# A change to a kernel

A Trainium2 kernel in raw Bass. Each change is traced through the code before it is run; then its result is given, and at the end why.

## The inputs

From the reference program:

~~~python
kernel_name = 'mk_prb_d4_jaxref_r8_b40d29'
~~~

The reference program's inputs, by name, type and shape:

~~~text
L0_attn_x: float32 [16, 256, 128]
L0_attn_Wq: float32 [128, 128]
L0_attn_bq: float32 [128]
L0_attn_Wk: float32 [128, 128]
L0_attn_bk: float32 [128]
L0_attn_Wv: float32 [128, 128]
L0_attn_bv: float32 [128]
L0_attn_Wo: float32 [128, 128]
L0_attn_bo: float32 [128]
L0_ffn_weight: float32 [128, 128]
L0_ffn_alpha: float32 [1]
L0_ffn_bias: float32 [128]
L1_attn_norm_scale: float32 [128]
L1_attn_wq: float32 [128, 16, 64]
L1_attn_wk: float32 [128, 16, 64]
L1_attn_wv: float32 [128, 16, 64]
L1_attn_w_out: float32 [16, 64, 128]
L1_attn_b_out: float32 [128]
L1_ffn_gate_w: float32 [128, 8]
L1_ffn_gate_b: float32 [8]
L1_ffn_w1: float32 [8, 128, 512]
L1_ffn_w3: float32 [8, 128, 512]
L1_ffn_w2: float32 [8, 512, 128]
L2_attn_w_qkv: float32 [384, 128]
L2_attn_w_out: float32 [128, 128]
L2_ffn_Wr: float32 [128, 8]
L2_ffn_br: float32 [8]
L2_ffn_ln_g: float32 [128]
L2_ffn_ln_b: float32 [128]
L2_ffn_W1: float32 [8, 128, 512]
L2_ffn_b1: float32 [8, 512]
L2_ffn_W2: float32 [8, 512, 128]
L2_ffn_b2: float32 [8, 128]
L3_attn_W_kv_down: float32 [128, 128]
L3_attn_W_k_up: float32 [128, 128]
L3_attn_W_v_up: float32 [128, 128]
L3_attn_W_q: float32 [128, 128]
L3_attn_W_q_rope: float32 [128, 32]
L3_attn_W_k_rope: float32 [128, 32]
L3_attn_W_o: float32 [128, 128]
L3_ffn_gate_w: float32 [128, 8]
L3_ffn_gate_b: float32 [8]
L3_ffn_w1: float32 [8, 128, 512]
L3_ffn_b1: float32 [8, 512]
L3_ffn_w2: float32 [8, 512, 128]
L3_ffn_b2: float32 [8, 128]
L3_ffn_ws1: float32 [128, 512]
L3_ffn_bs1: float32 [512]
L3_ffn_ws2: float32 [512, 128]
L3_ffn_bs2: float32 [128]
~~~

## The kernel

This version passes the check below. Parts that the changes do not touch are left out, as marked.

~~~python
from contextlib import ExitStack
import numpy as np
import concourse.bass as bass
from concourse import mybir
ALU = mybir.AluOpType
ACT = mybir.ActivationFunctionType
AX = mybir.AxisListType
F32 = mybir.dt.float32
BF16 = mybir.dt.bfloat16
HALF = mybir.dt.float16
I32 = mybir.dt.int32
P = 128
SEQ = 256
CHUNK = 512
TILES = CHUNK // P
TOKENS = 16 * SEQ
ALL = TOKENS // P
NCH = TOKENS // CHUNK
HEADS = 16
# ... lines 20 to 23 left out
HD1 = 64
ROPE = 32
STEPS = 16
VW = HD1 + 2
LINE = 384
# ... lines 29 to 33 left out
SCALE1 = HD1 ** -0.5
# ... lines 35 to 54 left out
        self.sem, self.per, self.base, total = sem, per, {}, 0
# ... lines 56 to 60 left out
    def wait(self, eng, stage, i, k=0):
# ... lines 62 to 92 left out
def build_program(nc, A, out):
    ctx = ExitStack()
    with ctx:
        def sb(name, shape, dt=F32):
            return ctx.enter_context(nc.sbuf_tensor(name, shape, dt))
        def bank(name):
            return ctx.enter_context(nc.psum_tensor(name, [P, CHUNK], F32))
# ... lines 100 to 108 left out
        head_rows = nc.dram_tensor("head_rows", [2, HEADS, 3, 8, CHUNK], HALF).ap()
# ... lines 110 to 112 left out
        ident = sb("ident", [P, P])
        ident16 = sb("ident16", [P, P], BF16)
        mask16 = sb("mask16", [P, P], BF16)
        before = sb("before", [P, P])
        head_pick = sb("head_pick", [P, 4])
        pick16 = sb("pick16", [E, E * P], HALF)
# ... lines 119 to 123 left out
        cos_t = sb("cos_t", [P, SEQ])
        sin_t = sb("sin_t", [P, SEQ])
# ... lines 126 to 134 left out
        b2 = sb("b2", [E, 2, 2, P], HALF)
        wm = sb("wm", [P, 2, 3, PIECES * P], HALF)
        wm2 = sb("wm2", [P, 2, 2, PIECES * P], HALF)
        experts = {1: wm, 2: wm2, 3: wm}
        region = sb("region", [P, 4096])
        w1 = wm2[:, :, 0, :]
        W1Q, W1K, W1V, W1O = 0, 1024, 2048, 3072
        w3d = region[:, 0:128]
        w3k = region[:, 128:256]
        w3v = region[:, 256:384]
        w3q = region[:, 384:512]
        w3o = region[:, 512:640]
        w3qr = region[:, 640:672]
        w3kr = region[:, 672:704]
        ws1 = region[:, 1024:1536]
        ws2 = region[:, 1536:2048].rearrange("p (n d) -> p n d", n=FB)
        bs2_row = region[0:1, 2560:2560 + P]
        rope_w = region[:, 2048:2560].rearrange("p (n r c) -> p n r c", n=4, r=4)
        stats8 = sb("stats8", [P, TILES, 8])
        stats, mv4 = stats8[:, :, 0:6], stats8[:, :, 6:8]
        mv = sb("mv", [P, ALL, 2])
        rstd = sb("rstd", [P, 4, ALL])
        sc = sb("sc", [P, 9, ALL])
        gate_w = sb("gate_w", [P, 2, ALL])
        slot_no = sb("slot_no", [P, 2, ALL], I32)
        cnt = sb("cnt", [P, 4, E])
        tile_e = sb("tile_e", [P, 2, MOST])
        tile_ei = sb("tile_ei", [1, MOST], I32)
        dest_no = sb("dest_no", [P, 4], I32)
        dest_f = sb("dest_f", [P, 4])
        xnT = sb("xnT", [P, CHUNK])
        v1 = sb("v1", [P, TILES, HEADS * HD1])
        qT = sb("qT", [P, 4, CHUNK])
        kT = sb("kT", [P, 2, CHUNK])
        tmp = sb("tmp", [P, 2, CHUNK])
        prob = sb("prob", [P, 3, CHUNK])
        probT = sb("probT", [P, 2, CHUNK])
        nmax = sb("nmax", [P, 4, 2])
        psum_row = sb("psum_row", [P, 4, 2])
        rrow = sb("rrow", [P, 4, 2])
        b1_row = sb("b1_row", [P, P])
# ... lines 176 to 181 stand in the diff
        xn = tmp[:, 0, :].rearrange("p (t d) -> p t d", t=TILES)
        w0 = qT[:, 2, :].rearrange("p (n d) -> p n d", n=4)
        w0f = kT[:, 1, 0:P]
        prob_flat = prob[:, :, :].rearrange("p a c -> p (a c)")
        tern = prob_flat[:, 0:3 * P].rearrange("p (n d) -> p n d", n=3)
        mask32 = prob_flat[:, 3 * P:4 * P]
        rows = v1[0:ROWS, 0, 0:P]
        head_sum = prob_flat[:, 4 * P:5 * P]
        blank = prob_flat[:, 5 * P:5 * P + 4 * ROW].rearrange("p (t c) -> p t c", t=4)
        pick32 = probT[0:E, :, :].rearrange("p a c -> p (a c)").rearrange("p (e d) -> p e d", e=E)
        b2_32 = oT[0:E, 1, 0:2 * P].rearrange("p (n d) -> p n d", n=2)
        w2raw = v1[:, 1, 0:4 * P].rearrange("p (n i) -> p n i", n=4)
        lg = qT[:, :, :].rearrange("p a (b t e) -> p (a b) t e", b=2, e=E)
        flat1 = v1[:, :, :].rearrange("p t c -> p (t c)")
        hids = [flat1[:, c * CHUNK:(c + 2) * CHUNK].rearrange("p (h c) -> p h c", h=2) for c in (0, 5)]
        hb = flat1[:, 2 * CHUNK:4 * CHUNK].bitcast(HALF).rearrange("p (h n c) -> p h n c", h=2, n=2)
        x32 = flat1[:, 4 * CHUNK:5 * CHUNK].rearrange("p (b c) -> p b c", b=2)
        xb = kT[:, 0, :].bitcast(HALF).rearrange("p (b n c) -> p b n c", b=2, n=2)
        xg = prob_flat[:, 0:4 * ROW].rearrange("p (b t c) -> p b t c", b=2, t=2)
        xg_b = [prob_flat[:, 2 * ROW * b:2 * ROW * (b + 1)]
                .rearrange("p (t c) -> p t c", t=2) for b in range(2)]
        y_sb = probT[:, 0, :].rearrange("p (b t d) -> p b t d", b=2, t=2)
        x16 = [a.bitcast(HALF).rearrange("p (n c) -> p n c", n=2) for a in (xnT[:, :], tmp[:, 1, :])]
        q16 = qT[:, 0:2, :].rearrange("p a c -> p (a c)").bitcast(HALF).rearrange("p (b n c) -> p b n c", b=2, n=2)
        k16 = kT[:, :, :].rearrange("p a c -> p (a c)").bitcast(HALF).rearrange("p (b n c) -> p b n c", b=2, n=2)
# ... lines 207 to 213 stand in the diff
        p16_2 = flat1[:, 4 * LINE:8 * LINE].bitcast(HALF).rearrange("p (b n c) -> p b n c", b=2, n=2)
        N_P16 = 4
        parts = flat1[:, 8 * LINE:8 * LINE + 2 * CHUNK].bitcast(HALF).rearrange("p (n c) -> p n c", n=4)
        rot = prob[:, 0:2, :]
        rotated = prob[:, 2, :]
        shared_h = flat1[:, 0:4 * CHUNK].rearrange("p (n c) -> p n c", n=4)
        cT3 = oT[:, 1, :]
        k_stack = kT[:, :, :].rearrange("p a c -> p (a c)").bitcast(HALF).rearrange("p (g c) -> p g c", g=4)
        nm_rows = xnT[0:4, 0:SEQ].bitcast(HALF).rearrange("p (b c) -> p b c", b=2)
        nm_own = nm16[:, :, :].rearrange("p b (q a h) -> p b a q h", a=2, h=2)
        o_tok, oT2 = tmp[:, 1, :], tmp[:, 0, :]
        kept = {}
        for layer, free in ((2, wm), (3, wm2)):
            far = free[:, 0, :, :].rearrange("p n c -> p (n c)")
            near = free[:, 1, :, :].rearrange("p n c -> p (n c)")
            n_v = TILES * 2 * HEADS * VW2
            kept[layer] = {
                "xT": far[:, 0:2 * ALL * P].bitcast(F32).rearrange("p (i c) -> p i c", i=NCH),
                "v": [near[:, b * n_v:(b + 1) * n_v].rearrange("p (t n h c) -> p t n h c", t=TILES, n=2, h=HEADS)
                      for b in range(2)],
                "q": [near[:, 2 * n_v + b * CHUNK:2 * n_v + (b + 1) * CHUNK] for b in range(2)],
                "k": [near[:, 2 * n_v + (2 + b) * CHUNK:2 * n_v + (3 + b) * CHUNK] for b in range(2)],
                "p": [p16_2[:, b, :, :] for b in range(2)]
                + [near[:, at:at + 4 * LINE].rearrange("p (n c) -> p n c", n=2)
                   for at in (2 * n_v + 4 * CHUNK, 2 * n_v + 4 * CHUNK + 4 * LINE)]}
        def stack4(a):
            return a.rearrange("p (j c) -> p j c", j=4)
        far_stacks = load2[:, :].bitcast(HALF)
        near_stacks = qT[:, :, :].rearrange("p a c -> p (a c)").bitcast(HALF)
        tail_stack = stack4(region[:, 3072:4096].bitcast(HALF))
        head_q = {2: [stack4(near_stacks[:, 0:2048]), stack4(near_stacks[:, 2048:4096]), tail_stack,
                      stack4(prob_flat[:, 0:1024].bitcast(HALF))],
                  3: [stack4(far_stacks[:, 0:2048]), stack4(far_stacks[:, 4096:6144]), stack4(near_stacks[:, 0:2048]),
                      stack4(kT[:, :, :].rearrange("p a c -> p (a c)").bitcast(HALF))]}
# ... lines 248 to 252 left out
        mo = [bank("mo0"), bank("mo1")]
        pt = bank("pt")
        ob = bank("ob")
        duo = ctx.enter_context(nc.psum_tensor("duo", [P, 2, CHUNK], F32))
        trio = [mo[0], mo[1], pt]
        sco = [duo[:, 0, :], duo[:, 1, :]]
        shared_up_bank = [mo[0], mo[1], ob, sco[0]]
# ... lines 260 to 305 left out
        k_made = event("k_made", A1=8)
# ... lines 307 to 309 left out
        v_ones = sem("v_ones")
        v_ones2 = sem("v_ones2")
        max_full = event("max_full", A=2 * STEPS)
        diag_made = event("diag_made", A1=STEPS)
# ... lines 314 to 407 left out
        CONSTS = [(ident[:, :], "ident"), (mask32, "causal"), (head_sum, "head_sum"),
# ... lines 409 to 415 left out
        def _(sp):
# ... lines 417 to 432 left out
            for n, name in enumerate(("L1_ffn_gate_b", "L2_ffn_br", "L3_ffn_gate_b")):
                load(rb[:, n, :], A[name].rearrange("(a p) -> a p", a=1).broadcast_to([P, E]), const_in)
# ... lines 435 to 439 left out
            load(alpha, A["L0_ffn_alpha"].rearrange("(a p) -> a p", a=1).broadcast_to([P, 1]), att_in[0])
# ... lines 441 to 450 left out
            load(region[:, W1Q:W1Q + 1024], A["L1_attn_wq"].rearrange("d h e -> d (h e)"), att_in[1])
            load(region[:, W1K:W1K + 1024], A["L1_attn_wk"].rearrange("d h e -> d (h e)"), att_in[1])
            load(region[:, W1V:W1V + 1024], A["L1_attn_wv"].rearrange("d h e -> d (h e)"), att_in[1])
            load(region[:, W1O:W1O + 1024].rearrange("p (j d) -> p j d", j=8), A["L1_attn_w_out"].rearrange("h e d -> (h e) d").rearrange("(j p) d -> p j d", p=P), att_in[1])
            load(b1_row[0:1, :], A["L1_attn_b_out"].rearrange("(a p) -> a p", a=1), att_in[1])
            sp.wait_ge(const_in, 16 * N_CONST)
            for l in TOP:
                dst = slot_rows[l].rearrange("(t p) c -> p t c", p=P)
                for t in range(4):
                    n = len(range(t, SLOT_TILES[l] * SLOTS // P, 4))
                    sp.dma_start(dst[:, t:SLOT_TILES[l] * SLOTS // P:4, :],
                                 blank[:, t:t + 1, :].broadcast_to([P, n, ROW])).then_inc(blank_sent, 16)
            def feed_attention(layer):
# ... lines 464 to 470 left out
                def put_rows(n, kind):
# ... lines 472 to 475 left out
                    for b, plane in enumerate(planes[kind]):
                        sp.dma_start(head_rows[kind][:, b, :, :], parts[:, plane, :]).then_inc(rows_put[kind], 16)
                def load_heads(n, g, kind):
                    if n:
                        s_full.wait(sp, stage, n - 1, 8 * g + 7)
                    if layer == 3:
                        proj_read_v.wait(sp, stage, n, rope_made[kind])
                        sp.dma_start((head_q[3], head_k3)[kind][g][0:HEAD0, :, :],
                                     rope[kind][0:HEAD0, :].rearrange("p (o c) -> p o c", o=1)
                                     .broadcast_to([HEAD0, 4, CHUNK])).then_inc(stack_in[g], 16)
                    sp.wait_ge(rows_put[kind], put_count(layer, n + 1))
                    own = head_rows[kind][4 * g:4 * g + 4]
                    if layer == 3:
                        sp.dma_start((head_q[3], head_k3)[kind][g][HEAD0:HEAD0 + OWN_ROWS, :, :],
                                     own.rearrange("j b e c -> (b e) j c")).then_inc(stack_in[g], 16)
                    elif kind:
                        sp.dma_start(k_stack[0:4 * OWN_ROWS, g, :], own.rearrange("j b e c -> (j b e) c"))\
                            .then_inc(stack_in[g], 16)
                    else:
                        for j in range(4):
                            sp.dma_start(head_q[2][g][OWN_ROWS * j:OWN_ROWS * (j + 1), j, :],
                                         own[j].rearrange("b e c -> (b e) c")).then_inc(stack_in[g], 16)
                def send_rows(i, e):
                    g, b = e // 2, e % 2
                    nm_turned.wait(sp, stage, i, e)
                    own = slice(SEQ * b, SEQ * (b + 1))
                    row = MAX_ROW[layer]
                    sp.dma_start(head_q[layer][g][row:row + 1, :, own], nm_rows[:, b, :]).then_inc(nm_in[b], 16)
# ... lines 504 to 532 left out
            def feed_experts(layer):
                sp.wait_ge(rows_sent[layer], 16 * ALL * TOP[layer])
                stage_closed(sp, f"A{layer}")
                def step(s, half, b, first):
# ... lines 537 to 542 left out
            def feed_combine(layer):
# ... lines 544 to 546 left out
                def step(c, half, b, first):
                    if not first:
                        x_made.wait(sp, f"C{layer}", c - 2)
                    for j in range(TOP[layer]):
                        sp.dma_start(qT[:, 2 * b + j, :].rearrange("p (t d) -> p t d", t=TILES),
                                     results[layer][bass.ds(c * CHUNK + TOKENS * j, CHUNK), :]
# ... lines 553 to 578 left out
        def _(pool):
            pool.memset(pow_half[:, :], -0.5).then_inc(setup_g, 1)
            pool.wait_ge(setup_g, 1)
            def norms(layer):
# ... lines 583 to 590 left out
                link(pool.tensor_scalar(rstd[:, 0, :], mv[:, :, 1], LN_EPS, None, ALU.add))
                last = pool.tensor_tensor(rstd[:, 1, :], rstd[:, 0, :], pow_half[:, :], ALU.pow)
                if layer in (1, 2):
                    link(last)
                    link(pool.tensor_tensor(rstd[:, 2, :], rstd[:, 1, :], rstd[:, 1, :], ALU.mult))
                    link(pool.tensor_tensor(rstd[:, 0, :], rstd[:, 2, :], mv[:, :, 1], ALU.mult))
                    link(pool.tensor_scalar(rstd[:, 2, :], rstd[:, 0, :], RMS_EPS if layer == 1 else LN_EPS,
                                            None, ALU.add))
                    link(pool.tensor_tensor(rstd[:, 0, :], rstd[:, 2, :], pow_half[:, :], ALU.pow))
                    last = pool.tensor_tensor(rstd[:, 3, :], rstd[:, 1, :], rstd[:, 0, :], ALU.mult)
# ... lines 601 to 606 left out
            def attention(layer):
# ... lines 608 to 621 left out
                for i in range(NCH):
                    for p in range(STEPS):
                        if layer == 1:
                            if p + 1 < STEPS or i < NCH - 1:
                                step1(diag_made, pool, i, p + 1)
# ... lines 627 to 635 left out
            def send_results(layer):
                def step(s, half, b, first):
# ... lines 638 to 666 left out
        def _(act):
# ... lines 668 to 676 left out
            copy(w2t[:, :, :], mo[0][:, :].rearrange("p (n i) -> p n i", n=4)).then_inc(setup_a, 1)
# ... lines 678 to 707 left out
            copy(w1[:, 0, :], region[:, :]).then_inc(w1_high, 1)
# ... lines 709 to 741 left out
            def experts_act(layer):
# ... lines 743 to 763 left out
                def step(s, half, b, first):
# ... lines 765 to 768 left out
                    for h in range(2):
# ... lines 770 to 784 left out
                        if h == 0:
                            if not (start or (isinstance(s, int) and s == 1)):
                                y_sent_before(act, b, half)
# ... lines 788 to 804 left out
                def y_sent_before(eng, b, half):
                    results_sent(eng, layer, b, half - 1)
# ... lines 807 to 815 left out
            def attention(layer):
# ... lines 817 to 848 left out
                def exps(i, p, h):
# ... lines 850 to 853 left out
                    own = slice(LINE * h, LINE * (h + 1))
                    act.activation(p32_2[:, p % 2, own], src, ACT.Exp)
                    act.activation(kept[layer]["p"][p % N_P16][:, 0, own], src, ACT.Exp).then_inc(p_high.sem, 1)
# ... lines 857 to 899 left out
            def v_evac(i, j):
                v_full.wait(act, "A1", i, j)
                copy(v16[:, j % 2, :, 0, :, 0:HD1], misc[:, :].rearrange("p (t h c) -> p t h c", t=TILES, h=2))\
                    .then_inc(v_high.sem, 1)
            def exps(i, p, h):
                s_full.wait(act, "A1", i, 2 * p + h)
                step1(p_low, act, i, 2 * (p - 1) + h)
                act.activation(p32[:, h, :], mo[h][:, :], ACT.Exp)
                act.activation(p16[:, p % 2, h, 0, :], mo[h][:, :], ACT.Exp).then_inc(p_high.sem, 1)
# ... lines 909 to 960 left out
        def _(pe):
            def mm(dst, lhsT, rhs, start, stop):
                return pe.matmul(dst, lhsT, rhs, start=start, stop=stop)
            def mm3(dst, left, right, start, stop):
                mm(dst, left(0), right(0), start, False)
                mm(dst, left(1), right(0), False, False)
                return mm(dst, left(0), right(1), False, stop)
            pe.wait_ge(const_in, 16 * N_CONST)
            pe.transpose(misc[:, 0:ROWS], rows[:, :], ident[0:ROWS, 0:ROWS]).then_inc(setup_pe, 1)
            pe.wait_ge(setup_a, 2)
            pe.wait_ge(setup_v, 1)
            mm(misc[:, 0:1], ones[:, :], tsum[:, 0:1], True, True).then_inc(setup_pe, 1)
            pe.wait_ge(att_in[0], 16 * N_ATT[0])
            for n in range(4):
                ins = pe.transpose(mo[0][:, n * P:(n + 1) * P], w2raw[:, n, :], ident[:, :])
            ins.then_inc(setup_pe, 1)
            pe.wait_ge(setup_v, 6)
            pe.transpose(misc[:, 0:P], tern[:, 2, :], ident[:, :]).then_inc(setup_pe, 1)
# ... lines 979 to 983 left out
            def turn_x(stage, i, dst=misc):
                xn_made.wait(pe, stage, i, 3)
                for t in range(TILES):
                    ins = pe.transpose(dst[:, t * P:(t + 1) * P], xn[:, t, :], ident[:, :])
                ins.then_inc(xn_turned.sem, 1)
            def finish(stage, i):
                yT_made.wait(pe, stage, i, 0)
                for t in range(TILES):
                    ins = pe.transpose(misc[:, t * P:(t + 1) * P], yT[:, t * P:(t + 1) * P], ident[:, :])
                ins.then_inc(y_turned.sem, 1)
            def shared_up(c, n):
                if c:
                    sh_act.wait(pe, "S3", c - 1, n)
                mm(shared_up_bank[n][:, :], ws1[:, n * P:(n + 1) * P], turned_rows_of(3, c), True, True)\
                    .then_inc(sh_up.sem, 1)
            def shared_down(c, n):
                dst = shared_out[c % 2]
                if n == 0:
                    if c >= 2:
                        sh_added.wait(pe, "S3", c - 2)
                    for t in range(TILES):
                        mm(dst[:, P * t:P * (t + 1)], ones[0:1, :], bs2_row, t == 0, False)
                sh_act.wait(pe, "S3", c, n)
                for t in range(TILES):
                    ins = mm(dst[:, P * t:P * (t + 1)], shared_h[:, n, P * t:P * (t + 1)], ws2[:, n, :], False,
                             n == FB - 1 and t == TILES - 1)
                ins.then_inc(sh_down.sem, 1)
            def router(layer):
# ... lines 1012 to 1021 left out
                def turn_chunk(i, first):
# ... lines 1023 to 1025 left out
                    for t in range(TILES):
                        ins = pe.transpose(pt[:, t * P:(t + 1) * P], xn[:, t, :], ident[:, :])
                    ins.then_inc(xn_turned.sem, 1)
                def logits(i):
                    xT_made.wait(pe, stage, i)
                    for t in range(TILES):
                        ins = mm(misc[:, bass.ds(i * (TILES * E) + t * E, E)], tile_of(layer, i, t),
# ... lines 1033 to 1048 left out
                mm(misc[:, 0:ALL * E], before[:, :], chosen, True, True)
                mm(misc[:, ALL * E:2 * ALL * E], ones[:, :], chosen, True, True).then_inc(ranks_full.sem, 1)
# ... lines 1051 to 1059 left out
            def experts_pe(layer):
# ... lines 1061 to 1066 left out
                def turn_rows(s, b, half, start):
                    pe.wait_ge(xg_in[b], half * 16 + 16 * (1 + parity_tiles(layer, b)))
                    if not start:
                        xl_made.wait(pe, stage, s - 2, xl_last)
                    for t in range(2):
                        ins = pe.transpose(pt[:, SLOTS * b + P * t:SLOTS * b + P * (t + 1)], xg_b[b][:, t, 0:P],
                                           ident[:, :])
                    ins.then_inc(xg_turned.sem, 1)
                def up(s, b, h, e, start):
                    if h == 0:
                        xl_made.wait(pe, stage, s, xl_last)
                    for n, bank_, full in ((0, sco[h], up_full), (1, mo[h], gate_full))[:2 if layer == 1 else 1]:
# ... lines 1079 to 1089 left out
                def down(s, b, h, e, start):
# ... lines 1091 to 1094 left out
                    for t in range(2):
                        y = dst[:, P * t:P * (t + 1)]
                        if h == 0 and layer > 1:
                            for hl in range(2):
                                mm(y, pick16[:, bass.ds(e * P, P)], b2[:, layer - 2, hl, :], t == 0 and hl == 0, False)
# ... lines 1100 to 1108 left out
                def step(s, half, b, e_before, e, load_next):
# ... lines 1110 to 1112 left out
                    for h in range(2):
# ... lines 1114 to 1118 left out
                        if h == 0 and not end:
                            turn_rows(s + 1, 1 - b, half + b, start)
                    return e_next
                def run(s, half, count):
                    e_before, e = None if isinstance(s, int) and s == 0 else expert(s - 1), expert(s)
                    for k in range(count):
                        e_before, e = e, step(s + k, half + k // 2, k % 2, e_before, e, k < count - 1)
# ... lines 1126 to 1134 left out
            def attention(layer):
# ... lines 1136 to 1141 left out
                def project(dst, w, src):
                    mm(dst[:, :], w, src, True, True).then_inc(proj_full.sem, 1)
                def rope(dst, n, src):
                    project(dst, rope_w[:, n, :, :].rearrange("p r c -> p (r c)"), src)
                def values(i, dst, w, src):
                    for t in range(TILES):
                        ins = mm(dst[:, t * P:(t + 1) * P], src(t), w, t == 0, t == TILES - 1)
# ... lines 1149 to 1187 left out
                def twice(a):
                    return a.rearrange("p (o c) -> p o c", o=1).broadcast_to([P, 2, P])
# ... lines 1190 to 1192 left out
                nm_bank = [misc[0:4, 0:P], misc[0:4, P:SEQ]] if layer == 2 else                     [duo[0:4, 0, LINE:CHUNK], duo[0:4, 1, LINE:CHUNK]]
                def turn_maxima(i, e):
# ... lines 1195 to 1197 left out
                    for qt in range(2):
                        ins = mm(nm_bank[qt], nm16[:, e % 2, 4 * qt:4 * qt + 4], ident_h[:, :], True, True)
                    ins.then_inc(nm_full.sem, 1)
                def maxima(i, p):
# ... lines 1202 to 1207 left out
                    q0, k0 = SEQ * b, SEQ * b
                    for qt in range(2):
                        for h in range(2):
                            q, k = rows_of(g, jj, h, MAX_ROW[layer])
                            mm(duo[:, h, P * qt:P + SEQ * qt], q[:, q0 + P * qt:q0 + P * qt + P], k[:, k0:k0 + P + P * qt],
                               qt == 0, False)
                    for h in range(2):
                        mm(own_tiles(duo[:, h, 0:LINE]), ident16[:, :], twice(mask16[:, :]), False, True)\
                            .then_inc(max_full.sem, 1)
                def scores(i, p):
# ... lines 1218 to 1220 left out
                    q0, k0 = SEQ * b, SEQ * b
                    for kt in range(2):
                        for h in range(2):
# ... lines 1224 to 1227 left out
                            mm(trio[u % 3][:, SEQ * kt:SEQ + P * kt], k[:, k0 + P * kt:k0 + P * kt + P],
                               q[:, q0 + P * kt:q0 + SEQ], kt == 0, False)
                    for h in range(2):
                        mm(own_tiles(trio[(2 * p + h) % 3][:, 0:LINE]), mask16[:, :], twice(ident16[:, :]), False, True)\
                            .then_inc(s_full.sem, 1)
                def average(i, parity, p):
# ... lines 1234 to 1237 left out
                    for h in range(2):
                        for qt in range(2):
                            at = SLOT * (8 * h + 4 * jj + 2 * b + qt)
                            for kt in range(qt + 1):
                                for pl, vl in ((0, 0), (1, 0), (0, 1)):
                                    c = LINE * h + P * (qt + kt)
                                    ins = mm(ob[:, at:at + SLOT], after["p"][p % N_P16][:, pl, c:c + P],
# ... lines 1245 to 1247 left out
                def turn_o(i):
# ... lines 1249 to 1253 left out
                    for t in range(TILES):
                        ins = pe.transpose(acc[:, t * P:(t + 1) * P], o_tok[:, t * P:(t + 1) * P], ident[:, :])
                    ins.then_inc(o_turned.sem, 1)
                def out_proj(i):
# ... lines 1258 to 1260 left out
                    for t in range(TILES):
                        ins = mm(acc[:, P * t:P * (t + 1)], oT2[:, P * t:P * (t + 1)], w2t[:, 3, :] if layer == 2 else w3o,
# ... lines 1263 to 1282 left out
                        if more:
                            prepare(i + 1, p)
                    if not more:
                        average(i, parity, STEPS - 2)
                        average(i, parity, STEPS - 1)
                        turn_o(i)
                        out_proj(i)
                for p in PREPARE:
                    prepare(0, p)
                for p in range(-LEAD[layer], 0):
                    at = rows_ahead(layer, p, True)
                    if at:
                        turn_maxima(*at)
                    maxima(*ahead(layer, p, True))
                for i in range(NCH):
                    chunk(i, i % 2, i < NCH - 1)
            with pe.Fori(0, NCH) as i:
                turn_x("L0", i)
                xT_made.wait(pe, "L0", i, 0)
                for n, dst in enumerate((sco[0], sco[1], pt)):
                    mm(dst[:, :], w0[:, n, :], xnT[:, :], True, True).then_inc(proj_full.sem, 1)
                mm(acc[:, :], w0f, xnT[:, :], True, False)
                proj_read_a.wait(pe, "L0", i, 3)
                mm(ob[:, :], head_sum, qT[:, 1, :], True, True).then_inc(proj_full.sem, 1)
                proj_read_v.wait(pe, "L0", i, 1)
                mm(acc[:, :], w0[:, 3, :], oT[:, 0, :], False, True).then_inc(acc_full.sem, 1)
                finish("L0", i)
            pe.sem_inc(done["pe"], 1)
            router(1)
# ... lines 1312 to 1318 stand in the diff
                    ins = pe.transpose(ob[:, t * P:(t + 1) * P], xn[:, t, :], ident[:, :])
                ins.then_inc(xn_turned.sem, 1)
            def q_proj(i, j, parity):
                if j == 0:
                    xT_low.wait(pe, "A1", i)
                step1(v_made, pe, i, j - 1)
                mm3(misc[:, :], w1_block(W1Q, j), lambda hl: x16[parity][:, hl, :], True, True).then_inc(q_full.sem, 1)
            def k_proj(i, j, parity):
                step1(oT_made, pe, i, j - 3)
                mm3(ob[:, :], w1_block(W1K, j), lambda hl: x16[parity][:, hl, :], True, True).then_inc(k_full.sem, 1)
            def v_proj(i, j, parity):
                q_made.wait(pe, "A1", i, j)
                for t in range(TILES):
                    ins = mm3(misc[:, t * P:(t + 1) * P], lambda hl: x16[parity][:, hl, t * P:(t + 1) * P],
                              w1_block(W1V, j), t == 0, t == TILES - 1)
                ins.then_inc(v_full.sem, 1)
            def head_rows(h):
                return slice(HD1 * h, HD1 * (h + 1))
            def maxima(i, p):
                j, b = p // 2, p % 2
                if b == 0:
                    q_high.wait(pe, "A1", i, j)
                    k_high.wait(pe, "A1", i, j)
                for qt in range(2):
                    for h in range(2):
                        step1(nmax_made, pe, i, 2 * (p - 1) + h)
                        r, q0 = head_rows(h), SEQ * b + P * qt
                        ins = mm(sco[h][:, SEQ * qt:SEQ * (qt + 1)], q16[r, j % 2, 0, q0:q0 + P],
                                 k16[r, j % 2, 0, SEQ * b:SEQ * (b + 1)], True, True)
                        if qt:
                            ins.then_inc(max_full.sem, 1)
            def scores(i, p):
                j, b = p // 2, p % 2
                diag_made.wait(pe, "A1", i, p)
                if b == 0:
                    q_made.wait(pe, "A1", i, j)
# ... lines 1355 to 1362 stand in the diff
                            r, k0 = head_rows(h), SEQ * b + P * kt
                            end = ql == 1 and kt == 1
                            ins = mm(mo[h][:, SEQ * kt:SEQ * (kt + 1)], k16[r, j % 2, kl, k0:k0 + P],
                                     q16[r, j % 2, ql, SEQ * b:SEQ * (b + 1)], False, end)
                            if end:
                                ins.then_inc(s_full.sem, 1)
            def average(i, p):
                j, b = p // 2, p % 2
                if b == 0:
                    v_made.wait(pe, "A1", i, j)
                step1(o_made, pe, i, p - 1)
                for h in range(2):
                    p_low.wait(pe, "A1", i, 2 * p + h)
                    for qt in range(2):
                        at = (2 * h + qt) * VW
                        for kt in range(2):
                            for pl, vl in ((0, 0), (1, 0), (0, 1)):
                                k0 = SEQ * kt + P * qt
                                ins = mm(pt[:, at:at + HD1 + 1], p16[:, p % 2, h, pl, k0:k0 + P],
                                         v16[:, j % 2, 2 * b + kt, vl, h, 0:HD1 + 1],
                                         (h, qt, kt, pl, vl) == (0, 0, 0, 0, 0), (h, qt, kt, vl) == (1, 1, 1, 1))
                ins.then_inc(av_full.sem, 1)
            def turn_o(i, j):
                o_made.wait(pe, "A1", i, 2 * j + 1)
                step1(k_made, pe, i, j + 2) if not (isinstance(i, int) and i == NCH - 1 and j + 2 >= 8) else None
                for t in range(TILES):
                    ins = pe.transpose(ob[:, t * P:(t + 1) * P], o_tok1[:, j % 2, t, :], ident[:, :])
                ins.then_inc(o_turned.sem, 1)
            def out_proj(i, j):
                oT_made.wait(pe, "A1", i, j)
                if j == 0:
                    step1(x_made, pe, i, -1)
                    for t in range(TILES):
                        mm(acc[:, P * t:P * (t + 1)], ones[0:1, :], b1_row[0:1, :], t == 0, False)
                for t in range(TILES):
                    ins = mm(acc[:, P * t:P * (t + 1)], oT[:, j % 2, P * t:P * (t + 1)],
                             region[:, W1O + P * j:W1O + P * (j + 1)], False, j == 7 and t == TILES - 1)
# ... lines 1400 to 1465 left out
        def _(dve):
# ... lines 1467 to 1469 left out
            dve.tensor_scalar(tsum[:, 2:3], tsum[:, 1:2], 0.7 / (P * P), None, ALU.mult).then_inc(setup_v, 1)
            dve.tensor_scalar(tsum[:, 3:4], tsum[:, 1:2], -0.7 / (P * P), None, ALU.mult).then_inc(setup_v, 1)
            dve.wait_ge(setup_v, 3)
            dve.tensor_scalar(tern[:, 1, :], tern[:, 0, :], tsum[:, 3:4], alpha, ALU.is_lt, ALU.mult)\
                .then_inc(setup_v, 1)
            dve.tensor_scalar(tern[:, 2, :], tern[:, 0, :], tsum[:, 2:3], alpha, ALU.is_gt, ALU.mult)\
# ... lines 1476 to 1478 left out
            dve.tensor_tensor(bias0[:, :], cols[:, COL["L0_attn_bo"]:COL["L0_attn_bo"] + 1],
                              cols[:, COL["L0_ffn_bias"]:COL["L0_ffn_bias"] + 1], ALU.add).then_inc(setup_v, 1)
            dve.tensor_copy(ident16[:, :], ident[:, :]).then_inc(setup_v, 1)
# ... lines 1482 to 1506 left out
            def normalise(stage, i, dst, slot, k):
                for t in range(TILES):
                    tile = i * TILES + t
                    dve.tensor_scalar(dst(tile, t), x[:, bass.ds(tile, 1), :].rearrange("p a d -> p (a d)"),
                                      mv[:, bass.ds(tile, 1), 0:1].rearrange("p a d -> p (a d)"),
                                      rstd[:, slot, bass.ds(tile, 1)],
                                      ALU.subtract, ALU.mult).then_inc(xn_made.sem, 1)
# ... lines 1514 to 1517 left out
            def finish(stage, i):
                y_turned.wait(dve, stage, i, 0)
                dst = x[:, bass.ds(i * TILES, TILES), :]
                dve.tensor_tensor(dst, dst, misc[:, :].rearrange("p (t d) -> p t d", t=TILES), ALU.add)\
                    .then_inc(x_made.sem, 1)
            def along(a, n=ALL, m=E):
                return a.rearrange("p (t o) -> p t o", o=1).broadcast_to([P, n, m])
            def across(a, n=ALL, m=E):
                return a.rearrange("p (o e) -> p o e", o=1).broadcast_to([P, n, m])
            def best(ch, src, onehot, top, first, rank):
                ch.link(dve.tensor_reduce(top, src, AX.X, ALU.max))
                ch.link(dve.tensor_tensor(first, src, along(top), ALU.is_equal))
                ch.link(dve.tensor_tensor(first, first, across(rank_w[:, :]), ALU.mult))
                ch.link(dve.tensor_reduce(rank, first, AX.X, ALU.max))
                ch.link(dve.tensor_tensor(onehot, first, along(rank), ALU.is_equal))
            def add_shared(c):
                sh_down.wait(dve, "S3", c, FB - 1)
                dst = x[:, TILES * c:TILES * (c + 1), :]
                dve.tensor_tensor(dst, dst, shared_out[c % 2][:, :].rearrange("p (t d) -> p t d", t=TILES), ALU.add)\
                    .then_inc(sh_added.sem, 1)
            def router(layer):
# ... lines 1539 to 1551 left out
                dve.tensor_tensor(lg[:, 0, :, :], misc[:, 0:ALL * E].rearrange("p (t e) -> p t e", t=ALL),
                                  across(rb[:, layer - 1, :]), ALU.add).then_inc(lg_made.sem, 1)
# ... lines 1554 to 1558 left out
                if layer == 2:
                    ch.last(dve.tensor_tensor(lg[:, 3, :, :], lg[:, 0, :, :], along(sc[:, 0, :]), ALU.subtract))
                    route_exp.wait(dve, "T2", 0)
                    ch.link(dve.tensor_reduce(sc[:, 1, :], lg[:, 4, :, :], AX.X, ALU.add))
                    ch.link(dve.reciprocal(gate_w[:, 0, :], sc[:, 1, :]))
                    chosen = lg[:, 1, :, :]
                else:
                    ch.link(dve.scalar_tensor_tensor(out=lg[:, 3, :, :], in0=lg[:, 1, :, :], scalar=-BIG,
                                                     in1=lg[:, 0, :, :], op0=ALU.mult, op1=ALU.add))
                    best(ch, lg[:, 3, :, :], lg[:, 4, :, :], sc[:, 1, :], lg[:, 2, :, :], sc[:, 8, :])
                    ch.last(dve.tensor_tensor(sc[:, 2, :], sc[:, 1, :], sc[:, 0, :], ALU.subtract))
                    ch.link(dve.tensor_tensor(lg[:, 5, :, :], lg[:, 1, :, :], lg[:, 4, :, :], ALU.add))
                    route_exp.wait(dve, f"T{layer}", 0)
                    ch.link(dve.tensor_scalar(sc[:, 4, :], sc[:, 3, :], 1.0, 2.0 if layer == 1 else 1.0,
                                              ALU.add, ALU.mult))
                    ch.link(dve.reciprocal(gate_w[:, 0, :], sc[:, 4, :]))
                    ch.link(dve.tensor_tensor(gate_w[:, 1, :], gate_w[:, 0, :], sc[:, 3, :], ALU.mult))
# ... lines 1576 to 1583 left out
                while reach < ALL:
                    ch.last(dve.tensor_copy(b[:, 0:reach, :], a[:, 0:reach, :]))
                    ch.link(dve.tensor_tensor(b[:, reach:ALL, :], a[:, reach:ALL, :], a[:, 0:ALL - reach, :], ALU.add))
# ... lines 1587 to 1594 left out
                ch.link(dve.tensor_reduce(cnt[:, 1, :], cmp, AX.X, ALU.add))
                pair = small[:, 0:E * E].rearrange("p (e f) -> p e f", e=E)
                ch.link(dve.tensor_tensor(pair, across(cnt[:, 1, :], E), before_e[:, :, :], ALU.mult))
                ch.link(dve.tensor_reduce(cnt[:, 2, :], pair, AX.X, ALU.add))
                ch.link(dve.tensor_tensor(cnt[:, 3, :], cnt[:, 2, :], cnt[:, 1, :], ALU.add))
                at = lg[:, 7, :, :]
                ch.link(dve.tensor_tensor(at, a, tile_sum, ALU.subtract))
                ch.link(dve.tensor_tensor(at, at, in_tile, ALU.add))
                ch.link(dve.scalar_tensor_tensor(out=at, in0=across(cnt[:, 2, :]), scalar=float(SLOTS), in1=at,
                                                 op0=ALU.mult, op1=ALU.add))
                for j in range(TOP[layer]):
                    ch.link(dve.tensor_tensor(lg[:, 0, :, :], lg[:, (1, 4)[j], :, :], at, ALU.mult))
                    ch.link(dve.tensor_reduce(sc[:, 2, :], lg[:, 0, :, :], AX.X, ALU.add))
# ... lines 1608 to 1613 left out
                ch.link(dve.tensor_reduce(tile_e[:, 0, 0:n_tiles], big, AX.X, ALU.add))
                ch.link(dve.tensor_scalar(tile_e[:, 0, 0:n_tiles], tile_e[:, 0, 0:n_tiles], float(E - 1), None, ALU.min))
                ch.last(dve.tensor_scalar(tile_e[:, 1, 0:n_tiles], tile_e[:, 0, 0:n_tiles], -1.0, float(E),
                                          ALU.mult, ALU.add))
# ... lines 1618 to 1623 left out
            def experts_dve(layer):
# ... lines 1625 to 1640 left out
                def gate(s, h, hid=hids[0]):
# ... lines 1642 to 1644 left out
                    dve.scalar_tensor_tensor(out=hid[:, h, :], in0=hids[1][:, h, :], scalar=1.0, in1=sco[h][:, :],
                                             op0=ALU.add, op1=ALU.mult).then_inc(gated.sem, 1)
                    gated.wait(dve, stage, s, 2 * h)
                    gate_full.wait(dve, stage, s, h)
                    dve.tensor_tensor(hid[:, h, :], hid[:, h, :], mo[h][:, :], ALU.mult).then_inc(gated.sem, 1)
                def place(s, b):
                    f = dest_f[:, 2 * b:2 * b + 2]
                    dve.tensor_scalar(f, xg_b[b][:, :, FIRST_COL], tile_e[:, 1, bass.ds(s, 1)], float(TOKENS),
                                      ALU.not_equal, ALU.mult).then_inc(dest_f_made.sem, 1)
                    dest_f_made.wait(dve, stage, s, 0)
                    dve.tensor_tensor(f, f, xg_b[b][:, :, ID_COL], ALU.add).then_inc(dest_f_made.sem, 1)
# ... lines 1656 to 1662 left out
                place(0, 0)
                def step(s, half, b, first):
                    end = isinstance(s, int) and s == last
                    start = isinstance(s, int) and s == 0
                    for h in range(2):
# ... lines 1668 to 1679 left out
                        if h == 0:
                            if not end:
                                rows_low(s + 1, 1 - b, start)
                            if not start:
                                place_int(s - 1, 1 - b, half - 1 + b)
                                dest_made.wait(dve, stage, s - 1)
                            if not end:
                                place(s + 1, 1 - b)
# ... lines 1688 to 1693 left out
            def combine(layer):
# ... lines 1695 to 1697 left out
                def step(c, half, b, first):
                    dve.wait_ge(yc_in[b], half * (16 * TOP[layer]) + (16 * TOP[layer] + before_layer))
                    for j in range(TOP[layer]):
                        for t in range(TILES):
                            tile = c * TILES + t
                            xt = x[:, bass.ds(tile, 1), :].rearrange("p a d -> p (a d)")
                            last = dve.scalar_tensor_tensor(out=xt, in0=qT[:, 2 * b + j, t * P:(t + 1) * P],
                                                            scalar=gate_w[:, j, bass.ds(tile, 1)], in1=xt,
                                                            op0=ALU.mult, op1=ALU.add)
# ... lines 1707 to 1726 left out
            def attention(layer):
# ... lines 1728 to 1754 left out
                def low(i, n, src, by):
                    proj_read_a.wait(dve, stage, i, proj_read_a.per[stage] - 2 + n // 2)
                    take(dve.scalar_tensor_tensor(out=parts[:, n + 1, :], in0=src[:, :], scalar=by,
                                                  in1=parts[:, n, :], op0=ALU.mult, op1=ALU.subtract))
                def both(a):
                    return a.rearrange("p (b c) -> p b c", b=2)
                def times(i, n, src, full, by):
                    proj_full.wait(dve, stage, i, full)
                    table = (cos_t, sin_t)[n]
                    take(dve.scalar_tensor_tensor(
                        out=both(rot[:, n, :]), in0=both(src[:, :]), scalar=by,
                        in1=table[:, :].rearrange("p (b c) -> p b c", b=1).broadcast_to([P, 2, SEQ]),
                        op0=ALU.mult, op1=ALU.mult))
                def rotated_parts(i, first, dst, low_rows):
                    proj_read_v.wait(dve, stage, i, first - 1)
                    take(dve.tensor_tensor(rotated, rot[:, 0, :], rot[:, 1, :], ALU.add))
# ... lines 1771 to 1809 left out
                def turn_rows(i, e):
# ... lines 1811 to 1814 left out
                    src = misc[0:4, 0:SEQ].rearrange("p (q c) -> p q c", q=2) if layer == 2 else duo[0:4, :, LINE:CHUNK]
# ... lines 1816 to 1822 left out
                def scale_o(i, g):
# ... lines 1824 to 1827 left out
                    place = o_tok.rearrange("p (t g j h d) -> p t g j h d", t=TILES, g=4, j=2, h=2)
                    for h in range(2):
                        ins = dve.tensor_tensor(
                            place[:, :, g, :, h, :], got[:, h, :, 0:8].rearrange("p (j t) d -> p t j d", j=2),
                            r16[:, h, :].rearrange("p (j t o) -> p t j o", j=2, o=1).broadcast_to([P, TILES, 2, 8]),
                            ALU.mult)
                    ins.then_inc(o_made.sem, 1)
                def add(event, made, i, k):
                    event.wait(dve, stage, i, k)
                    dst = x[:, bass.ds(i * TILES, TILES), :]
                    dve.tensor_tensor(dst, dst, acc[:, :].rearrange("p (t d) -> p t d", t=TILES), ALU.add)\
                        .then_inc(made.sem, 1)
                def chunk(i, parity, more):
                    begun = not (isinstance(i, int) and i == 0)
                    for p in range(STEPS):
# ... lines 1843 to 1852 left out
                        if p == (9 if layer == 2 else 3) and begun:
                            add(acc_full, x_made, i - 1, 0)
                        if more:
                            prepare(i + 1, 1 - parity, p)
                    if not more:
                        scale_o(i, 3)
                        add(acc_full, x_made, i, 0)
                for p in PREPARE:
                    prepare(0, 0, p)
                for p in range(-LEAD[layer], 0):
                    at = rows_ahead(layer, p, True)
                    if at:
                        turn_rows(*at)
                    maxima(*ahead(layer, p, True))
                chunks1(dve, chunk)
            dve.wait_ge(x_in, 16 * NCH)
            with dve.Fori(0, NCH) as i:
                measure("N0", i)
            dve.wait_ge(rstd_made, 1)
            with dve.Fori(0, NCH) as i:
                normalise("L0", i, to_xn, 1, 0)
                proj_read_a.wait(dve, "L0", i, 1)
                dve.tensor_tensor(qT[:, 0, :], oT[:, 0, :], yT, ALU.add).then_inc(proj_read_v.sem, 1)
                proj_full.wait(dve, "L0", i, 3)
                dve.tensor_tensor(oT[:, 0, :], kT[:, 0, :], ob[:, :], ALU.mult).then_inc(proj_read_v.sem, 1)
                finish("L0", i)
                x_made.wait(dve, "L0", i)
                measure("L0", i)
            dve.sem_inc(done["dve"], 1)
            split(1)
            dve.wait_ge(w1_high, 1)
            dve.tensor_tensor(w1[:, 1, :], region[:, :], w1[:, 0, :], ALU.subtract).then_inc(w1_low, 1)
            dve.wait_ge(w1_low, 1)
            dve.memset(v16[:, :, :, 0, :, HD1:HD1 + 1], 1.0).then_inc(v_ones, 1)
# ... lines 1887 to 1892 stand in the diff
                col = COL["L1_attn_norm_scale"]
                dve.scalar_tensor_tensor(out=x16[parity][:, 1, :], in0=ob[:, :], scalar=cols[:, col:col + 1],
                                         in1=x16[parity][:, 0, :], op0=ALU.mult, op1=ALU.subtract)\
                    .then_inc(xT_low.sem, 1)
            def q_low(i, j):
                q_high.wait(dve, "A1", i, j)
                dve.scalar_tensor_tensor(out=q16[:, j % 2, 1, :], in0=misc[:, :], scalar=SCALE1,
                                         in1=q16[:, j % 2, 0, :], op0=ALU.mult, op1=ALU.subtract)\
                    .then_inc(q_made.sem, 1)
            def k_low(i, j):
                k_high.wait(dve, "A1", i, j)
                dve.tensor_tensor(k16[:, j % 2, 1, :], ob[:, :], k16[:, j % 2, 0, :], ALU.subtract)\
                    .then_inc(k_made.sem, 1)
            def v_low(i, j):
                v_high.wait(dve, "A1", i, j)
                dve.tensor_tensor(v16[:, j % 2, :, 1, :, 0:HD1], misc[:, :].rearrange("p (t h c) -> p t h c", t=TILES, h=2),
                                  v16[:, j % 2, :, 0, :, 0:HD1], ALU.subtract).then_inc(v_made.sem, 1)
            def maxima(i, p):
                for h in range(2):
                    max_full.wait(dve, "A1", i, 2 * p + h)
                    dve.tensor_reduce(nmax[:, 2 * (p % 2) + h, :], sco[h][:, :].rearrange("p (q k) -> p q k", q=2),
# ... lines 1914 to 1923 stand in the diff
                got = pt[:, 0:4 * VW].rearrange("p (g c) -> p g c", g=4)
                rr = rrow[:, :, :].rearrange("p a c -> p (a c)")[:, 4 * b:4 * b + 4]
                dve.reciprocal(rr, got[:, :, HD1]).then_inc(rrow_made.sem, 1)
                rrow_made.wait(dve, "A1", i, p)
                dve.tensor_tensor(o_tok1[:, j % 2, 2 * b:2 * b + 2, :].rearrange("p q (h c) -> p h q c", h=2),
                                  got[:, :, 0:HD1].rearrange("p (h q) c -> p h q c", h=2),
                                  rr.rearrange("p (h q o) -> p h q o", h=2, o=1).broadcast_to([P, 2, 2, HD1]), ALU.mult)\
                    .then_inc(o_made.sem, 1)
            def add_out(i):
                acc_full.wait(dve, "A1", i)
                dst = x[:, bass.ds(i * TILES, TILES), :]
                dve.tensor_tensor(dst, dst, acc[:, :].rearrange("p (t d) -> p t d", t=TILES), ALU.add)\
                    .then_inc(x_made.sem, 1)
            def chunk(i, parity, more):
                begun = not (isinstance(i, int) and i == 0)
                for p in range(STEPS if more else STEPS + 1):
                    if p < STEPS:
                        if p + 1 < STEPS:
                            maxima(i, p + 1)
                        elif more:
                            maxima(i + 1, 0)
                    if p >= 1:
                        scale_o(i, p - 1)
                    elif begun:
                        scale_o(i - 1, STEPS - 1)
                    j = p // 2 + 1
                    if p < STEPS and (j < 8 or more):
                        if p % 2 == 0:
                            q_low(i + j // 8, j % 8)
# ... lines 1953 to 1995 left out
def constants():
# ... lines 1997 to 2000 left out
    freqs = np.outer(inv_freq, np.arange(SEQ, dtype=f32)).astype(f32)
    sign = np.where(p % ROPE < ROPE // 2, -1.0, 1.0).astype(f32)
    own = (head[:, None] == np.arange(4)[None, :]).astype(f32)
    return {
        "ident": np.eye(P, dtype=f32),
        "causal": np.where(p[None, :] <= p[:, None], 0.0, -1e30).astype(f32),
        "head_sum": (p[:, None] // 8 == p[None, :] // 8).astype(f32),
        "head_pick": own,
        "expert_pick": np.repeat(np.eye(E, dtype=f32)[:, :, None], P, axis=2),
        "rank_w": np.broadcast_to(np.arange(E, 0, -1, dtype=f32), (P, E)).copy(),
        "before": np.triu(np.ones((P, P), f32), 1),
        "before_e": np.broadcast_to(np.tril(np.ones((E, E), f32), -1), (P, E, E)).copy(),
        "multiples": np.broadcast_to(np.arange(0, TOKENS, SLOTS, dtype=f32), (P, TOKENS // SLOTS)).copy(),
        "tile_no": np.broadcast_to(np.arange(MOST, dtype=f32), (P, MOST)).copy(),
# ... lines 2015 to 2036 left out
~~~

## The check

Each version is built for the chip and then run in the instruction-level simulator with its race detector on. The run must end, and the outputs must be finite and agree with the reference within bounds. A version can fail by a data race, a semaphore race, a deadlock, NaN or inf, wrong values, a read of memory that it has not written, or a refusal by the build. The simulator fills memory that was never written with NaN and refuses most reads of bytes that still belong to an earlier tile.

## Change 1, to the kernel above

~~~diff
--- before.py
+++ after.py
@@ -176,6 +176,7 @@
         sixteen16 = sb("sixteen16", [P, P], HALF)
         r16 = sb("r16", [P, 2, 8])
         ident_h = sb("ident_h", [P, P], HALF)
+        ident_64 = sb("ident_64", [P, HD1])
         nm16 = sb("nm16", [P, 2, 8], HALF)
         oT = sb("oT", [P, 2, CHUNK])
         yT = tmp[:, 1, :]
@@ -207,7 +208,7 @@
         p32 = flat1[:, 0:2 * CHUNK].rearrange("p (h c) -> p h c", h=2)
         p16 = flat1[:, 2 * CHUNK:6 * CHUNK].bitcast(HALF).rearrange("p (b h n c) -> p b h n c", b=2, h=2, n=2)
         o_tok1 = flat1[:, 6 * CHUNK:8 * CHUNK].rearrange("p (b t c) -> p b t c", b=2, t=TILES)
-        diag16 = region[:, 0:CHUNK].bitcast(HALF).rearrange("p (b h c) -> p b h c", b=2, h=2)
+        diag16 = region[:, 0:SEQ].bitcast(HALF).rearrange("p (b h q c) -> p b h q c", b=2, h=2, q=2)
         v16 = region[:, CHUNK:CHUNK + 16 * VW].bitcast(HALF)\
             .rearrange("p (b t n h c) -> p b t n h c", b=2, t=TILES, n=2, h=2)
         p32_2 = flat1[:, 0:4 * LINE].rearrange("p (b c) -> p b c", b=2)
@@ -1312,7 +1313,7 @@
             pe.wait_ge(w1_low, 1)
             def w1_block(offset, j):
                 return lambda hl: w1[:, hl, offset + j * P:offset + (j + 1) * P]
-            pe.wait_ge(v_ones, 4)
+            pe.wait_ge(v_ones, 5)
             def turn_x1(i):
                 xn_made.wait(pe, "A1", i, 3)
                 for t in range(TILES):
@@ -1355,8 +1356,13 @@
                     k_made.wait(pe, "A1", i, j)
                 for h in range(2):
                     step1(p_high, pe, i, 2 * (p - 1) + h)
-                    mm(mo[h][:, :].rearrange("p (a c) -> p a c", a=2), sixteen16[:, :],
-                       diag16[:, p % 2, h, :].rearrange("p (a c) -> p a c", a=1).broadcast_to([P, 2, SEQ]), True, False)
+                for turn in range(2):
+                    for h in range(2):
+                        r = head_rows((h + turn) % 2)
+                        place = mo[h][:, :].rearrange("p (a q c) -> p a q c", a=2, q=2)
+                        mm(place[:, :, :, r], sixteen16[r, :],
+                           diag16[r, p % 2, h, :, :].rearrange("p (a q) c -> p a q c", a=1)
+                           .broadcast_to([HD1, 2, 2, HD1]), turn == 0, False)
                 for kl, ql in ((0, 0), (1, 0), (0, 1)):
                     for kt in range(2):
                         for h in range(2):
@@ -1887,6 +1893,8 @@
             dve.memset(v16[:, :, :, 1, :, HD1:HD1 + 1], 0.0).then_inc(v_ones, 1)
             dve.memset(sixteen16[:, :], 16.0).then_inc(v_ones, 1)
             dve.tensor_copy(ident_h[:, :], ident[:, :]).then_inc(v_ones, 1)
+            dve.tensor_tensor(ident_64[:, :], ident[:, 0:HD1], ident[:, HD1:P], ALU.add).then_inc(v_ones, 1)
+            dve.wait_ge(v_ones, 5)
             router(1)
             def x_low(i, parity):
                 xT_made.wait(dve, "A1", i)
@@ -1914,10 +1922,10 @@
                                       AX.X, ALU.max, negate=True).then_inc(nmax_made.sem, 1)
                 nmax_made.wait(dve, "A1", i, 2 * p + 1)
                 dve.scalar_tensor_tensor(
-                    out=diag16[:, p % 2, :, :].rearrange("p h (q c) -> p (h q) c", q=2),
-                    in0=ident[:, :].rearrange("p (o c) -> p o c", o=1).broadcast_to([P, 4, P]), scalar=1.0 / 16,
+                    out=diag16[:, p % 2, :, :, :].rearrange("p h q c -> p (h q) c"),
+                    in0=ident_64[:, :].rearrange("p (o c) -> p o c", o=1).broadcast_to([P, 4, HD1]), scalar=1.0 / 16,
                     in1=nmax[:, 2 * (p % 2):2 * (p % 2) + 2, :].rearrange("p h (q o) -> p (h q) o", o=1)
-                    .broadcast_to([P, 4, P]), op0=ALU.mult, op1=ALU.mult).then_inc(diag_made.sem, 1)
+                    .broadcast_to([P, 4, HD1]), op0=ALU.mult, op1=ALU.mult).then_inc(diag_made.sem, 1)
             def scale_o(i, p):
                 j, b = p // 2, p % 2
                 av_full.wait(dve, "A1", i, p)
~~~

### Trace

1. The diff, hunk by hunk.
- Hunk 1: a new SBUF tensor `ident_64`, [128, 64] fp32, 256 bytes per partition.
- Hunk 2: `diag16` shrinks from `region[:, 0:512]` to `region[:, 0:256]`, viewed as half [p, b=2, h=2, q=2, c=64].
- Hunk 3: TensorE waits for `v_ones` at 5 instead of 4.
- Hunk 4: in `scores`, one K=128 matmul per head into `mo[h]` becomes two K=64 matmuls per head, on partitions `r`, writing columns `r` of each 128-column block, with `start` only on `turn == 0`. The `p_high` waits for both heads now come first.
- Hunk 5: VectorE writes `ident_64`, increments `v_ones` a fifth time and waits for 5.
- Hunk 6: the `diag16` write uses `ident_64` and 64 columns.

2. Shapes and space. 256 fp32 give 512 halves, and 2·2·2·64 = 512. The old view was 1024 halves, so the new one lies inside it and below `v16` at `region[:, CHUNK:...]`. The DVE write has `out` [128, 4, 64], `in0` [128, 4, 64] and `in1` [128, 4, 64], all starting at partition 0. The matmul has `lhsT` [64, 128], `rhs` [64, 2, 2, 64] and output [128, 2, 2, 64], which is 256 columns inside one bank. SBUF grows by 256 bytes; the total cannot be formed from the printed lines.

3. Is `v_ones` counted right? The increments are the two `v16` memsets, the `sixteen16` memset, the `ident_h` copy and now the `ident_64` add, five in all on VectorE. `pe.wait_ge(v_ones, 5)` is met only when all five are complete. `dve.wait_ge(v_ones, 5)` orders the write of `ident_64` before its first read in DVE `maxima`. `ident` is loaded as a constant and was already read by `dve.tensor_copy(ident16[:, :], ident[:, :])` during setup. Whether another engine waits on `v_ones` in the lines left out is not visible. The printed counts agree.

4. Values. `ident_64[p, c] = ident[p, c] + ident[p, 64 + c]`, which is 1 where c = p mod 64. So `diag16[p, b, h, q, c] = nmax[p, h, q] / 16` at c = p mod 64, and 0 elsewhere. For r = 0:64, output column (a, q, c) sums 16·diag over k in 0..63, giving `nmax[c, h, q]`. For r = 64:128, column (a, q, 64 + c) gives `nmax[64 + c, h, q]`. The old matmul gave `nmax[c', h, q]` at column (a, q, c') for c' in 0..127. The two halves together reproduce it.

5. The four matmuls by hand. They are the same for every i and p, first, middle and last:
- M0: turn 0, h 0, rows 0:64, bank `mo[0]`, start.
- M1: turn 0, h 1, rows 64:128, bank `mo[1]`, start.
- M2: turn 1, h 0, rows 64:128, bank `mo[0]`, no start.
- M3: turn 1, h 1, rows 0:64, bank `mo[1]`, no start.

Then come the score matmuls, with h innermost and `r = head_rows(h)`: S0 on rows 0:64 into `mo[0]`, S1 on rows 64:128 into `mo[1]`, alternating.

6. Do the written-bits hold? The Trainium skill, "PSUM — Partial Sum Buffer", states that a starting matmul clears the bits of its whole bank on the quadrants it writes, and that a later matmul overwrites where the bit is clear. M0 has M=128, so it clears all of `mo[0]` and sets its 256 columns. M2 finds the other 256 columns clear and overwrites them. M1 and M3 do the same in `mo[1]`. All 512 columns then have their bits set, and the score matmuls accumulate. This closes, provided the writes land one after another.

7. Reuse of the banks across steps. `step1(p_high, pe, i, 2 * (p - 1) + h)` is still taken for h = 0 and 1, now before M0. For p = 5 these are indices 8 and 9, the two ScalarE `exps` of step 4, each incrementing on its second activation. `diag_made.wait(pe, "A1", i, p)` still precedes the read of `diag16`. DVE overwrites slot `p % 2` under the same waits as before, and the readers sit at the same place in the TensorE stream. No wait was removed.

8. Do two row tiles write one bank with nothing between them? The Trainium skill, "TensorE: Matmul & The Clock Gate", states that the row of the tile position follows the start partition of `lhsT` and `rhs`. It also states that matmuls on different row groups run concurrently, a few nanoseconds apart, starting and ending in program order. Ordered ends do not mean that the writes are disjoint in time.

In the passing code `mo[0]` receives one full-array matmul and then only row tile 0:64, and `mo[1]` then only row tile 64:128. The alternation overlaps different banks only.

After the change `mo[0]` is written by M0 (rows 0:64), M2 (rows 64:128) and S0 (rows 0:64). `mo[1]` is written by M1 (64:128), M3 (0:64) and S1 (64:128). Each output covers all four quadrants. None of M0 to M3 carries a `then_inc`, and no wait stands between them or before S0.

9. Does occupancy of the array separate them? Suppose matmuls on the same rows follow each other on those rows. M2 then follows M1, which overlaps M0 and ends just after it. M3 uses rows 0:64 and can follow M0, alongside M2. S0 follows M3 on rows 0:64, and S1 follows M2 on rows 64:128. In the ideal pairing each concurrent pair hits two banks, which is evidently the intent of `(h + turn) % 2`.

That separation rests on timing. S0 (`mo[0]`, rows 0:64) has no stated order against the last writes of M2 (`mo[0]`, rows 64:128) draining into PSUM, and likewise S1 against M3 in `mo[1]`. For kt = 0, S0 writes columns 0:256 and accumulates onto bytes that M2 writes, so these are the same bytes, from different row tiles.

The Trainium skill, "PSUM — Partial Sum Buffer", states that different row tiles cannot access one bank at the same time, that software must synchronise them, and that such writes in one bank × quadrant raise the collision error. No semaphore does so here.

10. Legality. Operands starting at partition 64 with 64 rows are already used through `k16[r, ...]`. The new `rhs` has a zero-step dim and three free dims, and the output is strided in runs of 64 fp32. Both are dim-0 partition patterns in SBUF and PSUM, in half and fp32 dtypes. No rule is broken by them.

11. Weighing. Shapes, counts, values and written-bits all close. The one open fault is in steps 8 and 9: unsynchronised TensorE writes from different row tiles into `mo[0]` and `mo[1]`, present in the very first `scores(0, 0)`. The intervening matmul on the other bank may keep them apart in practice, which leaves real room for a pass. The printed lines hold no wait that orders M0 against M2, so the forecast is a PSUM bank conflict reported as a data race.

Verdict before the run: it fails with a data race (chance of passing: 42 in 100).

### Result

The version failed with a data race.

~~~text
PsumBankConflict: PSUM bank conflict (core 0): PE WRITE(mo0) and the earlier PE WRITE(mo0) both use PSUM bank 2, partitions 0-31, and nothing orders them: the earlier instruction is PE instruction #212 and engine PE is only synchronized with PE instructions through #211. PSUM collision: two Tensor Engine matmuls from different row tiles (stationary operands at SBUF partitions 0 and 64, tiling mode 64x128) write the same PSUM bank quadrant (partitions 0-127 and 0-127) without ordering. The PE array runs different row tiles of one tiling mode concurrently; on trn2 this is NRT error 1004 (PSUM_COLLISION) at 4 or more fp32 columns per matmul and silently wrong sums at 1-2 columns.
Prior Instruction I-7508 :  PE Matmult wait:S[k_made]>=1 out=[dt.float32@mo0_set:[[512, 128], [128, 4], [1, 64]]] in=[dt.float16@region_set:[[8192, 64], [0, 2], [1, 128]], dt.float16@sixteen16_set:[[128, 64], [1, 128]]] start_tensor_calc=True stop_tensor_calc=False tile_size=(64, 128) tile_position=(0, 0) 
Current Instruction I-7510 :  PE Matmult out=[dt.float32@mo0_set+64:[[512, 128], [128, 4], [1, 64]]] in=[dt.float16@region_set+524288:[[8192, 64], [0, 2], [1, 128]], dt.float16@sixteen16_set+8192:[[128, 64], [1, 128]]] start_tensor_calc=False stop_tensor_calc=False tile_size=(64, 128) tile_position=(64, 0) 
~~~

## Trying a fix

Steps 8 and 9 found this fault. PE instruction #212 is M0, the tile at (0, 0) writing `mo0`; the current instruction, at (64, 0) and output offset +64, is M2. Synchronization reaches only #211. M1 against M3, and the first scores against M2 and M3, need the same order: PE must wait for completed writes.

~~~diff
--- before.py
+++ after.py
@@ -313,4 +313,5 @@
         max_full = event("max_full", A=2 * STEPS)
         diag_made = event("diag_made", A1=STEPS)
+        seeded = event("seeded", A1=4 * STEPS)
         p_high = event("p_high", A=2 * STEPS)
         p_low = event("p_low", A1=2 * STEPS, A2=STEPS, A3=STEPS)
@@ -1358,4 +1359,6 @@
                     step1(p_high, pe, i, 2 * (p - 1) + h)
                 for turn in range(2):
+                    if turn:
+                        seeded.wait(pe, "A1", i, 4 * p + 1)
                     for h in range(2):
                         r = head_rows((h + turn) % 2)
@@ -1363,5 +1366,6 @@
                         mm(place[:, :, :, r], sixteen16[r, :],
                            diag16[r, p % 2, h, :, :].rearrange("p (a q) c -> p a q c", a=1)
-                           .broadcast_to([HD1, 2, 2, HD1]), turn == 0, False)
+                           .broadcast_to([HD1, 2, 2, HD1]), turn == 0, False).then_inc(seeded.sem, 1)
+                seeded.wait(pe, "A1", i, 4 * p + 3)
                 for kl, ql in ((0, 0), (1, 0), (0, 1)):
                     for kt in range(2):
~~~

Each step makes four increments. The wait at index `4 * p + 1` covers M0 and M1 before turn 1; the one at `4 * p + 3` covers M2 and M3 before the scores. Each later increment is ordered after the wait, so the counts do not race, and nothing waits on later work. The new risks are one more semaphore, whose total is not printed, and a fault that the first conflict hid. The values were already traced, so a pass is likely. Chance of passing: 84 in 100.

The patched version passed the check.

The pass shows that the patched version holds the order, the values and the semaphore counts in the simulator; it was not run on a chip. The patch cures the fault and keeps all four K=64 matmuls. It orders a little more than the fault needs: M2 also waits for M1, and the first score matmul into `mo[0]` also waits for M3, though each such pair is in different banks.

## Why change 1 failed

The rule comes from the message and from the page that step 9 cites, which agree: TensorE writes from different row tiles of one tiling mode into one bank × quadrant need software ordering. Before the change the K=128 matmul was no 64-row tile, and `head_rows(h)` gave the scores one row tile per bank. The hazard is the chip's; whether this pair overlaps in time there is not run.

The trace in hindsight. The forecast was right. Step 8 decided it: it listed M0 and M2 as unordered writers of `mo[0]`.

Step 9 rested on a guess about array occupancy and stressed S0 against M2, a later pair that the message does not name. The result settles the doubt of steps 9 and 11 for the checker: the matmul between them on `mo[1]` orders nothing. The build accepted the operands of step 10.

The patched version keeps the operands, columns and `start` flags of M0 to M3, so its passing outputs bear out steps 4 and 6. It also ran to the end with `v_ones` at 5, which fits the count of step 3, and without a race on `diag16`, which fits step 7; the event helpers that step 7 and the patch lean on are partly unprinted.

To carry over. When matmuls use different row tiles, as where a change splits a K=128 matmul into K=64 matmuls on partitions 0 and 64, list per PSUM bank the start partition of every writer's operands. Writes from two row tiles of one tiling mode that share a bank and a quadrant need a wait that covers the completion of the earlier write, or an explicit drain on PE, between them; disjoint columns or a matmul to another bank in between give no order.
